# Hoisting the first sequence's layer-norm prologue out of the guarded and unguarded program bodies on ScalarE, VectorE and GpSimd

A Trainium2 kernel in raw Bass, reviewed for correctness before it was run.

## The reference

~~~python
import numpy as np
import jax
import jax.numpy as jnp
def _softmax(x, axis=-1):
    return jax.nn.softmax(x, axis=axis)
def _gelu(x):
    return jax.nn.gelu(x, approximate=True)
def _silu(x):
    return jax.nn.silu(x)
def _sigmoid(x):
    return jax.nn.sigmoid(x)
def _layernorm(x, axis=-1, eps=1e-05):
    m = jnp.mean(x, axis=axis, keepdims=True)
    v = jnp.var(x, axis=axis, keepdims=True)
    return (x - m) / jnp.sqrt(v + eps)
def _scatter_add(tgt, idx, src, axis=0):
    return tgt.at[idx].add(src)
def _segment_sum(src, seg, n):
    return jax.ops.segment_sum(src, seg, n)
kernel_name = 'mk_hybrid_d1_jaxref_r4_a2e620'
def setup_inputs(seed: int=0):
    np.random.seed(seed)
    _w = jnp.asarray
    def _L0_attn_a_setup():
        import jax, jax.numpy as jnp
        import numpy as np
        N_HEADS = 16
        EPS = 1e-06
        def _feature_map(x):
            return jax.nn.elu(x) + 1.0
        key = jax.random.key(seed)
        k1, k2, k3 = jax.random.split(key, 3)
        B, S, D = (1, 512, 256)
        x = jax.random.normal(k1, (B, S, D), dtype=jnp.float32)
        causal_mask = jnp.tril(jnp.ones((S, S), dtype=bool))[None, None]
        W_qkv = jax.random.normal(k2, (D, 3 * D), dtype=jnp.float32) / np.sqrt(D)
        W_out = jax.random.normal(k3, (D, D), dtype=jnp.float32) / np.sqrt(D)
        return {'x': x, 'causal_mask': causal_mask, 'W_qkv': W_qkv, 'W_out': W_out}
    _L0_attn_a_in = _L0_attn_a_setup()
    def _L0_attn_b_setup():
        import jax, jax.numpy as jnp
        import numpy as np
        import math
        B, S, DIM = (2, 512, 256)
        H, KVH = (16, 4)
        HD = DIM // H
        WINDOW = 64
        ROPE_BASE = 10000.0
        EPS = 1e-06
        def _rms_norm(v):
            return v * jax.lax.rsqrt(jnp.mean(v * v, axis=-1, keepdims=True) + EPS)
        def _rope_tables(seqlen, dtype):
            inv_freq = 1.0 / ROPE_BASE ** (jnp.arange(0, HD, 2, dtype=jnp.float32) / HD)
            t = jnp.arange(seqlen, dtype=jnp.float32)
            freqs = jnp.outer(t, inv_freq)
            return (jnp.cos(freqs).astype(dtype)[None, None], jnp.sin(freqs).astype(dtype)[None, None])
        def _apply_rotary(v, cos, sin):
            half = v.shape[-1] // 2
            v1, v2 = (v[..., :half], v[..., half:])
            return jnp.concatenate((v1 * cos + v2 * sin, -v1 * sin + v2 * cos), axis=-1)
        key = jax.random.key(seed)
        ks = jax.random.split(key, 6)
        s = 0.02
        return {'x': jax.random.normal(ks[0], (B, S, DIM), jnp.float32), 'Wq': jax.random.normal(ks[1], (DIM, DIM), jnp.float32) * s, 'Wk': jax.random.normal(ks[2], (KVH * HD, DIM), jnp.float32) * s, 'Wv': jax.random.normal(ks[3], (KVH * HD, DIM), jnp.float32) * s, 'Wo': jax.random.normal(ks[4], (DIM, DIM), jnp.float32) * s, 'q_gain': jnp.ones((H,), jnp.float32), 'pair_mix': jnp.tile(jnp.eye(2, dtype=jnp.float32), (H // 2, 1, 1)) + 0.01 * jax.random.normal(ks[5], (H // 2, 2, 2), jnp.float32)}
    _L0_attn_b_in = _L0_attn_b_setup()
    def _L0_ffn_setup():
        import jax, jax.numpy as jnp
        import numpy as np
        EPS = 1e-05
        def _quantize(W):
            gamma = jnp.mean(jnp.abs(W))
            return jnp.clip(jnp.round(W / (gamma + EPS)), -1.0, 1.0)
        key = jax.random.key(seed)
        k_x, k_w1, k_b1, k_w2, k_b2 = jax.random.split(key, 5)
        n_embd = 256
        d_ff = 4 * n_embd
        B, S = (4, 1024)
        bound1 = 1.0 / np.sqrt(n_embd)
        bound2 = 1.0 / np.sqrt(d_ff)
        x = jax.random.normal(k_x, (B, S, n_embd), dtype=jnp.float32)
        W1 = jax.random.uniform(k_w1, (d_ff, n_embd), jnp.float32, -bound1, bound1)
        b1 = jax.random.uniform(k_b1, (d_ff,), jnp.float32, -bound1, bound1)
        W2 = jax.random.uniform(k_w2, (n_embd, d_ff), jnp.float32, -bound2, bound2)
        b2 = jax.random.uniform(k_b2, (n_embd,), jnp.float32, -bound2, bound2)
        return {'x': x, 'W1': W1, 'b1': b1, 'W2': W2, 'b2': b2}
    _L0_ffn_in = _L0_ffn_setup()
    _d = {'L0_attn_a_x': _L0_attn_a_in['x'], 'L0_attn_a_causal_mask': _L0_attn_a_in['causal_mask'], 'L0_attn_a_W_qkv': _L0_attn_a_in['W_qkv'], 'L0_attn_a_W_out': _L0_attn_a_in['W_out'], 'L0_attn_b_Wq': _L0_attn_b_in['Wq'], 'L0_attn_b_Wk': _L0_attn_b_in['Wk'], 'L0_attn_b_Wv': _L0_attn_b_in['Wv'], 'L0_attn_b_Wo': _L0_attn_b_in['Wo'], 'L0_attn_b_q_gain': _L0_attn_b_in['q_gain'], 'L0_attn_b_pair_mix': _L0_attn_b_in['pair_mix'], 'L0_ffn_W1': _L0_ffn_in['W1'], 'L0_ffn_b1': _L0_ffn_in['b1'], 'L0_ffn_W2': _L0_ffn_in['W2'], 'L0_ffn_b2': _L0_ffn_in['b2']}
    _x0 = _d['L0_attn_a_x']
    _d['L0_attn_a_x'] = jax.random.normal(jax.random.fold_in(jax.random.key(seed), 1), (32, 512, 256), dtype=_x0.dtype)
    del _x0
    return _d
def reference(L0_attn_a_x, L0_attn_a_causal_mask, L0_attn_a_W_qkv, L0_attn_a_W_out, L0_attn_b_Wq, L0_attn_b_Wk, L0_attn_b_Wv, L0_attn_b_Wo, L0_attn_b_q_gain, L0_attn_b_pair_mix, L0_ffn_W1, L0_ffn_b1, L0_ffn_W2, L0_ffn_b2):
    def _L0_attn_a_ref(x, causal_mask, W_qkv, W_out):
        import jax, jax.numpy as jnp
        import numpy as np
        N_HEADS = 16
        EPS = 1e-06
        def _feature_map(x):
            return jax.nn.elu(x) + 1.0
        B, S, D = x.shape
        H = N_HEADS
        hd = D // H
        qkv = x @ W_qkv
        q, k, v = jnp.split(qkv, 3, axis=-1)
        def to_heads(t):
            return t.reshape(B, S, H, hd).transpose(0, 2, 1, 3)
        q, k, v = (to_heads(q), to_heads(k), to_heads(v))
        phi_q = _feature_map(q)
        phi_k = _feature_map(k)
        k_cum = jnp.cumsum(phi_k, axis=2)
        kv = jnp.einsum('bhsi,bhsj->bhsij', phi_k, v)
        kv_cum = jnp.cumsum(kv, axis=2)
        numer = jnp.einsum('bhsi,bhsij->bhsj', phi_q, kv_cum)
        denom = jnp.einsum('bhsi,bhsi->bhs', phi_q, k_cum) + EPS
        attn_out = numer / denom[..., None]
        attn_out = attn_out.transpose(0, 2, 1, 3).reshape(B, S, D)
        return attn_out @ W_out
    def _L0_attn_b_ref(x, Wq, Wk, Wv, Wo, q_gain, pair_mix):
        import jax, jax.numpy as jnp
        import numpy as np
        import math
        B, S, DIM = (2, 512, 256)
        H, KVH = (16, 4)
        HD = DIM // H
        WINDOW = 64
        ROPE_BASE = 10000.0
        EPS = 1e-06
        def _rms_norm(v):
            return v * jax.lax.rsqrt(jnp.mean(v * v, axis=-1, keepdims=True) + EPS)
        def _rope_tables(seqlen, dtype):
            inv_freq = 1.0 / ROPE_BASE ** (jnp.arange(0, HD, 2, dtype=jnp.float32) / HD)
            t = jnp.arange(seqlen, dtype=jnp.float32)
            freqs = jnp.outer(t, inv_freq)
            return (jnp.cos(freqs).astype(dtype)[None, None], jnp.sin(freqs).astype(dtype)[None, None])
        def _apply_rotary(v, cos, sin):
            half = v.shape[-1] // 2
            v1, v2 = (v[..., :half], v[..., half:])
            return jnp.concatenate((v1 * cos + v2 * sin, -v1 * sin + v2 * cos), axis=-1)
        bsz, seqlen, dim = x.shape
        q = (x @ Wq.T).reshape(bsz, seqlen, H, HD).transpose(0, 2, 1, 3)
        k = (x @ Wk.T).reshape(bsz, seqlen, KVH, HD).transpose(0, 2, 1, 3)
        v = (x @ Wv.T).reshape(bsz, seqlen, KVH, HD).transpose(0, 2, 1, 3)
        q = _rms_norm(q)
        k = _rms_norm(k)
        cos, sin = _rope_tables(seqlen, q.dtype)
        q = _apply_rotary(q, cos, sin)
        k = _apply_rotary(k, cos, sin)
        q = q * q_gain.astype(q.dtype)[None, :, None, None]
        rep = H // KVH
        k_full = jnp.repeat(k, rep, axis=1)
        v_full = jnp.repeat(v, rep, axis=1)
        pos = jnp.arange(seqlen)
        mask = (pos[:, None] >= pos[None, :]) & (pos[:, None] - pos[None, :] < WINDOW)
        scale = 1.0 / math.sqrt(HD)
        scores = jnp.einsum('bhqd,bhkd->bhqk', q, k_full) * scale
        scores = jnp.where(mask[None, None], scores, jnp.finfo(scores.dtype).min)
        att = jax.nn.softmax(scores, axis=-1)
        y = jnp.einsum('bhqk,bhkd->bhqd', att, v_full)
        yp = y.reshape(bsz, H // 2, 2, seqlen, HD)
        y = jnp.einsum('bpitd,poi->bpotd', yp, pair_mix.astype(y.dtype)).reshape(bsz, H, seqlen, HD)
        out = y.transpose(0, 2, 1, 3).reshape(bsz, seqlen, dim) @ Wo.T
        return out
    def _L0_ffn_ref(x, W1, b1, W2, b2):
        import jax, jax.numpy as jnp
        import numpy as np
        EPS = 1e-05
        def _quantize(W):
            gamma = jnp.mean(jnp.abs(W))
            return jnp.clip(jnp.round(W / (gamma + EPS)), -1.0, 1.0)
        Wq1 = _quantize(W1)
        Wq2 = _quantize(W2)
        h = jax.nn.relu(jnp.einsum('bsd,fd->bsf', x, Wq1) + b1)
        out = jnp.einsum('bsf,df->bsd', h, Wq2) + b2
        return out
    x = L0_attn_a_x
    x = x + _L0_attn_a_ref(_layernorm(x, axis=-1), L0_attn_a_causal_mask, L0_attn_a_W_qkv, L0_attn_a_W_out)
    x = x + _L0_ffn_ref(_layernorm(x, axis=-1), L0_ffn_W1, L0_ffn_b1, L0_ffn_W2, L0_ffn_b2)
    x = x + _L0_attn_b_ref(_layernorm(x, axis=-1), L0_attn_b_Wq, L0_attn_b_Wk, L0_attn_b_Wv, L0_attn_b_Wo, L0_attn_b_q_gain, L0_attn_b_pair_mix)
    x = x + _L0_ffn_ref(_layernorm(x, axis=-1), L0_ffn_W1, L0_ffn_b1, L0_ffn_W2, L0_ffn_b2)
    return x
_drawn_inputs = setup_inputs
def setup_inputs(seed=0):
    import zlib
    import numpy as np
    out = dict(_drawn_inputs(seed))
    spreads = {'L0_attn_b_q_gain': (1.0, 0.6)}
    factors = {'L0_attn_b_Wq': 8.0,
     'L0_attn_b_Wk': 8.0,
     'L0_attn_b_Wv': 8.0,
     'L0_attn_b_Wo': 8.0,
     'L0_attn_b_pair_mix': 8.0,
     'L0_ffn_b1': 8.0,
     'L0_ffn_b2': 8.0}
    for name, (base, spread) in spreads.items():
        noise = np.random.default_rng([zlib.crc32(name.encode()), seed]).standard_normal(out[name].shape)
        drawn = base * np.exp(spread * noise) if base else spread * noise
        out[name] = jnp.asarray(drawn.astype(out[name].dtype))
    for name, factor in factors.items():
        out[name] = (out[name] * factor).astype(out[name].dtype)
    return out
~~~

## The kernel before

This version passed the check below.

Parts that the change does not touch are left out, as marked.

~~~python
from contextlib import ExitStack
import numpy as np
import concourse.bass as bass
from concourse import mybir
ALU = mybir.AluOpType
ACT = mybir.ActivationFunctionType
X = mybir.AxisListType.X
F32 = mybir.dt.float32
F32R = mybir.dt.float32r
BF16 = mybir.dt.bfloat16
P = 128
NSEQ, S, D = 32, 512, 256
NT = S // P
KB = D // P
H, HD = 16, 16
HB = H // KB
HV = HD + 1
VW = 2 * HD
FF = 4 * D
FB = FF // P
KVH = 4
REP = H // KVH
W = 64
NBL = S // W
QK = (H + KVH) * HD
NB = QK + KVH * HD
LN_EPS, A_EPS, RMS_EPS, Q_EPS = 1e-5, 1e-6, 1e-6, 1e-5
MASKED = -1e30
BR = 32
ROOT_SCALE = 0.375
UPS, DOWNS = 5, 4
ROOT_GUESS = 0x5F3759DF
SAFE_SCORE = 40.0
_WIDTHS = dict(ident=P, causal=P, heads=HB * HV, parity=2, qodd=P, qodd_rows=2 * P, qfirst_rows=2 * P, hot=2 * W,
# ... lines 35 to 39 left out
NCONST = _at
def constants():
# ... lines 42 to 52 left out
    put("qodd", np.where(np.tile(odd.T, (2, 1)), 0.0, MASKED))
# ... lines 54 to 66 left out
def build(nc, x, w_qkv, w_out, w_b, wo_b, gain, mix, w1, b1, w2, b2, const, out):
    with ExitStack() as ctx:
        def sb(name, shape, dt=F32):
            return ctx.enter_context(nc.sbuf_tensor(name, shape, dt))
        def sem(name):
            return ctx.enter_context(nc.semaphore(name))
        cst = sb("cst", [P, NCONST])
        C = {n: cst[:, a:b] for n, (a, b) in COL.items()}
# ... lines 75 to 98 left out
        wide_f, wide_i = sb("wide_f", [P, 2]), sb("wide_i", [P, 1], mybir.dt.int32)
        x0, x1, x2, x3 = (sb(f"x{n}", [P, NT, D]) for n in range(4))
        class Norm:
            def __init__(self, n):
# ... lines 103 to 116 left out
                self.lo = sem(n + "lo_ready")
        at, ff = Norm("at_"), Norm("ff_")
        f_r = sb("f_r", [P, 2, S])
        f_hh = sb("f_hh", [P, 2, S], F32R)
# ... lines 121 to 154 left out
        Q = [ctx.enter_context(nc.psum_tensor(f"Q{n}", [P, S], F32)) for n in range(4)]
        HID = [ctx.enter_context(nc.psum_tensor(f"HID{n}", [P, S], F32)) for n in range(2)]
        Y = [ctx.enter_context(nc.psum_tensor(f"Y{n}", [P, S], F32)) for n in range(2)]
# ... lines 158 to 185 left out
        AT_HID = (HID[0], HID[0])
        A_SCORES = B_SCORES = (Q[3], Q[0], Q[1], HID[1])
        ONE_HID, TWO_HID = (HID[0], HID[0]), (HID[0], HID[1])
        def turn_bank(t, j):
            return Q[3] if j and t == 0 else Q[2]
        QK_ORDER = (2, 3, 0, 1)
# ... lines 192 to 194 left out
        N_LOADS = 10
        N_PREPARED = 1
# ... lines 197 to 226 left out
        def _(sp):
            sp.dma_start(gains[:, 0:H], gain.partition_broadcast(P)).then_inc(gain_in, 16)
            def load(a):
                if needed(a * NT):
                    sp.wait_ge(a_out, a * NT)
                src = x[a] if isinstance(a, int) else x[bass.ds(a, 1)].rearrange("o s d -> (o s) d")
                sp.dma_start(x0[:], src.rearrange("(t p) d -> p t d", p=P)).then_inc(x_in, 16)
            load(0)
            sp.dma_start(cst[:], const).then_inc(loaded_first, 16)
# ... lines 236 to 272 left out
        def _(pe):
# ... lines 274 to 297 left out
            def at_half(turn, hf, own, carry):
                if turn is None:
                    return
                if hf:
                    pe.wait_ge(at.lo, turn * 2 + 1)
                elif own is not None:
                    pe.wait_ge(f_act, own * FB + 3)
                else:
                    pe.wait_ge(f_act, (carry + 1) * FB)
                norm_half(at, turn, hf, HID[0])
            def f_norm(turn):
                if needed(turn * FB):
# ... lines 310 to 319 left out
            def f_up(turn, fb, at_turn=None, banks=TWO_HID):
# ... lines 321 to 324 left out
                if fb == (UPS - 2 if banks is ONE_HID else UPS - 1) and at_turn is not None:
                    pe.wait_ge(at.lo, at_turn * 2 + 2)
                if banks is ONE_HID:
                    if fb:
# ... lines 329 to 368 left out
            def norm_for_b(s):
                if s.b > 0:
                    pe.wait_ge(b_ex, s.b * 2 * NBL)
                norm_transpose(at, second_turn(s.b), Q)
            def norm_for_a(s):
                pe.wait_ge(a_sm, (s.a + 1) * 16)
                norm_transpose(at, first_turn(s.next_a), Q)
            def qk(a, j, b_done=None):
                if a is None:
                    return
                m = QK_ORDER[j]
                if j == 0:
                    pe.wait_ge(at.lo, first_turn(a) * 2 + 2)
                    if b_done is not None:
                        pe.wait_ge(b_ex, (b_done + 1) * 2 * NBL)
                if j >= 2:
                    pe.wait_ge(a_rq_s, a * 4 + j - 1)
                three(Q[j % 2][:], lambda k: (wqkv_h[:, k, m * P:(m + 1) * P], wqkv_l[:, k, m * P:(m + 1) * P]),
                      lambda k: (at.xh[:, k, :], at.xl[:, k, :]), KB).then_inc(a_qk, 1)
            def qkv(b, t, a_done):
                if b is None:
                    return
                if t == 0:
                    pe.wait_ge(at.lo, second_turn(b) * 2 + 2)
                    pe.wait_ge(a_sm, a_done * 16)
                if t >= 2:
                    pe.wait_ge(b_v_s, b * NT + t - 1)
                three(Q[t % 2][:, 0:NB],
                      lambda k: (at.xh[:, k, t * P:(t + 1) * P], at.xl[:, k, t * P:(t + 1) * P]),
                      lambda k: (wb_h[:, k, :], wb_l[:, k, :]), KB).then_inc(b_qkv, 1)
            def program(guarded):
                def phase1(s):
# ... lines 401 to 412 left out
                    def values(pair):
# ... lines 414 to 416 left out
                        for half in range(2):
                            t = 2 * pair + half
                            mm = three(Q[2 + pair][:, half * D:(half + 1) * D],
                                       lambda k: (at.xh[:, k, t * P:(t + 1) * P], at.xl[:, k, t * P:(t + 1) * P]),
                                       lambda k: (wqkv_h[:, k, 2 * D:], wqkv_l[:, k, 2 * D:]), KB,
                                       start=(half == 0), loose=True)
# ... lines 423 to 564 left out
                def phase2(s):
# ... lines 566 to 746 left out
                    project(3)
                norm_transpose(at, 0, Q)
                qk(0, 0)
                qk(0, 1)
# ... lines 751 to 753 left out
        def _(act):
            def round_first():
                act.wait_ge(loaded_first, 32)
                act.activation(wqkv_h[:], st_a[:, 0:KB * 3 * D].rearrange("p (k n) -> p k n", k=KB), ACT.Copy).then_inc(rounded, 1)
            def round_rest():
# ... lines 759 to 762 left out
                act.activation(wob_h[:], mixed, ACT.Copy).then_inc(rounded, 1)
            def norm_hi(n, turn, banks, halves=range(2)):
                for hf in halves:
                    act.wait_ge(n.turned, turn * 2 + hf + 1)
                    act.activation(n.xh[:, :, hf * D:(hf + 1) * D],
                                   banks[hf][:, :].rearrange("p (k n) -> p k n", k=KB), ACT.Copy).then_inc(n.hi, 1)
            def f_norm(turn):
                if needed(turn * FB):
                    act.wait_ge(f_h, turn * FB)
                norm_hi(ff, turn, HID)
            def f_relu(turn, fb, banks=TWO_HID):
                act.wait_ge(f_h, turn * FB + fb + 1)
# ... lines 775 to 787 left out
            def norm_for_b(s, banks, halves=range(2)):
                done = NSEQ if s.a is None else s.a + 1
                act.wait_ge(a_qk, done * 4)
                act.wait_ge(a_vp, done * 2)
                norm_hi(at, second_turn(s.b), banks, halves)
            def norm_for_a(s, banks, halves=range(2)):
                if s.b is not None:
                    act.wait_ge(b_qkv, (s.b + 1) * NT)
                else:
                    act.wait_ge(a_qk, (s.a + 1) * 4)
                    act.wait_ge(a_vp, (s.a + 1) * 2)
                norm_hi(at, first_turn(s.next_a), banks, halves)
            def raw(b, t):
                if b is None:
# ... lines 802 to 811 left out
            def program(guarded):
# ... lines 813 to 891 left out
                def phase2(s):
# ... lines 893 to 895 left out
                        if turn is not None:
                            f_relu(turn, fb, ONE_HID)
                    def own_norm(half):
                        if own is not None:
                            if half == 0 and needed(own * FB):
                                act.wait_ge(f_h, own * FB)
                            norm_hi(ff, own, AT_HID, (half,))
                    def next_norm(half):
                        if s.next_a is not None:
                            norm_for_a(s, AT_HID, (half,))
                    def stack_hi(t):
                        act.wait_ge(b_qr_s, b * NT + t + 1)
                        if needed(b * NT + t - 1):
                            act.wait_ge(b_t, b * 8 + 2 * t - 2)
                        act.activation(b_qs[:, t % 2, :, 0, :], b_qr[:, t % 2, 0:H, :], ACT.Copy).then_inc(b_hi, 1)
                        act.activation(b_ks[:, t % 2, 0], b_qr[:, t % 2, H:, :].unsqueeze(2).broadcast_to([P, KVH, 2, HD]),
                                       ACT.Copy).then_inc(b_hi, 1)
                    def evacuate_q(t):
                        if t == 0 and needed(b * NT):
                            for group in b_s:
                                act.wait_ge(group, b * NT)
                        act.wait_ge(b_t, b * 8 + 2 * t + 1)
                        act.activation(b_qT[:, 2 * t:2 * t + 2, :].rearrange("p e (r q) -> p r e q", r=REP),
                                       turn_bank(t, 0)[:, :].rearrange("p (r e q) -> p r e q", r=REP, e=2), ACT.Copy).then_inc(b_te, 1)
                    def evacuate_k(t):
                        act.wait_ge(b_t, b * 8 + 2 * t + 2)
                        act.activation(b_kT[:, :, t * P:(t + 1) * P],
                                       turn_bank(t, 1)[:, 0:2 * P].rearrange("p (m n) -> p m n", m=2), ACT.Copy).then_inc(b_te, 1)
                    def exps(t):
                        j = b * NT + t
                        if needed(j):
                            act.wait_ge(b_o, j * KVH)
                        for g in range(KVH):
                            act.wait_ge(b_s[g], j + 1)
                            act.activation(b_p[:, g, :], B_SCORES[g][:, :], ACT.Exp).then_inc(b_ex, 1)
                    def evacuate_numer(t):
                        act.wait_ge(b_o, (b * NT + t + 1) * KVH)
                        if needed(b * NT + t):
                            act.wait_ge(b_nt, b * NT + t)
                        act.activation(b_nT.rearrange("p r (e q) -> p r e q", e=2),
                                       Q[3][:, :].rearrange("p (e r q) -> p r e q", e=2, r=REP), ACT.Copy).then_inc(b_ne, 1)
                    def y_hi(t):
                        act.wait_ge(b_t2, b * NT + t + 1)
                        if needed(b * NT + t):
                            act.wait_ge(b_pp, b * NT + t)
                        act.activation(b_yh[:], Q[2][:, 0:D].rearrange("p (k n) -> p k n", k=2), ACT.Copy).then_inc(b_h2, 1)
                    if b is None:
                        alone(own, carry, False)
                        norm_for_a(s, Q)
                        return
                    relu(5)
                    if s.a is not None:
                        raw(b, 2)
                    stack_hi(0)
                    if s.a is not None:
                        raw(b, 3)
                    evacuate_q(0)
                    evacuate_k(0)
                    relu(6)
                    exps(0)
                    stack_hi(1)
                    relu(7)
                    evacuate_numer(0)
                    evacuate_q(1)
                    own_norm(0)
                    evacuate_k(1)
                    own_norm(1)
                    stack_hi(2)
                    y_hi(0)
                    exps(1)
                    relu(0)
                    evacuate_q(2)
                    evacuate_numer(1)
                    stack_hi(3)
                    evacuate_k(2)
                    relu(1)
                    y_hi(1)
                    exps(2)
                    relu(2)
                    evacuate_q(3)
                    evacuate_numer(2)
                    next_norm(0)
                    evacuate_k(3)
                    exps(3)
                    next_norm(1)
                    y_hi(2)
                    evacuate_numer(3)
                    relu(3)
                    y_hi(3)
                    relu(4)
                round_first()
                norm_hi(at, 0, Q)
                round_rest()
                steps(act, phase1, phase2)
            both_ways(act, program)
        @block.vector
        def _(dve):
            dve.wait_ge(gain_in, 16)
            dve.tensor_reduce(wide_f[:, 0:1], gains[:, 0:H], X, ALU.max, apply_absolute_value=True).then_inc(setup, 1)
            dve.wait_ge(setup, 1)
            dve.tensor_scalar(wide_f[:, 1:2], wide_f[:, 0:1], SAFE_SCORE / HD ** 0.5, None, ALU.is_le).then_inc(setup, 1)
            dve.wait_ge(setup, 2)
            dve.tensor_scalar(wide_i[:], wide_f[:, 1:2], -1.0, 1.0, ALU.mult, ALU.add).then_inc(prepared, 1)
            def prepare_first():
                dve.wait_ge(loaded_first, 32)
                dve.wait_ge(rounded, 1)
                dve.tensor_tensor(wqkv_l[:], st_a[:, 0:KB * 3 * D].rearrange("p (k n) -> p k n", k=KB), wqkv_h[:],
                                  ALU.subtract).then_inc(prepared, 1)
            def mix_weights():
                dve.wait_ge(loaded, 16 * N_LOADS)
                for i in range(2):
                    dve.tensor_scalar(mixed[:, i, :], st_wo[:, 0, :], mixc[:, i:i + 1], None, ALU.mult).then_inc(setup, 1)
                dve.wait_ge(setup, 4)
                for i in range(2):
                    dve.scalar_tensor_tensor(out=mixed[:, i, :], in0=st_wo[:, 1, :], scalar=mixc[:, 2 + i:3 + i],
                                             in1=mixed[:, i, :], op0=ALU.mult, op1=ALU.add).then_inc(setup, 1)
            def weight_sums(j):
                dve.wait_ge(loaded, 16 * N_LOADS)
                for half in range(2):
                    dve.tensor_reduce(gsum[:, 2 * j + half:2 * j + half + 1], st_ffn[j][half], X, ALU.add,
                                      apply_absolute_value=True).then_inc(abs_sums, 1)
            def low_weights():
                dve.wait_ge(rounded, 4)
                for hi, lo, src in ((wout_h, wout_l, st_a[:, KB * 3 * D:KB * 4 * D].rearrange("p (k n) -> p k n", k=KB)),
                                    (wb_h, wb_l, st_wb.rearrange("p (k n) -> p k n", k=KB)), (wob_h, wob_l, mixed)):
                    dve.tensor_tensor(lo[:], src, hi[:], ALU.subtract).then_inc(prepared, 1)
                dve.wait_ge(prepared, 5)
            def thresholds():
                dve.wait_ge(setup_pe, 1)
                dve.tensor_scalar(thr[:, 0:2], Y[0][:, 0:2], 1.0 / (FF * D), Q_EPS, ALU.mult, ALU.add).then_inc(setup, 1)
                dve.wait_ge(setup, 7)
                dve.tensor_scalar(thr[:, 2:4], thr[:, 0:2], -0.5, None, ALU.mult).then_inc(setup, 1)
                dve.wait_ge(setup, 8)
                dve.tensor_scalar(thr[:, 0:2], thr[:, 0:2], 0.5, None, ALU.mult).then_inc(thr_set, 1)
            def small_tables():
                dve.wait_ge(ones_set, 5)
                dve.tensor_copy(b2r[:], b2f[:].unsqueeze(1).broadcast_to([4 * BR, 2, D])).then_inc(prepared, 1)
                dve.wait_ge(prepared, 6)
                for low in (slice(BR, 2 * BR), slice(3 * BR, 4 * BR)):
                    dve.tensor_tensor(b2r[low], b2f[low].unsqueeze(1).broadcast_to([BR, 2, D]), b2r[low], ALU.subtract).then_inc(prepared, 1)
                dve.tensor_copy(ident_b[:], ident).then_inc(prepared, 1)
                dve.tensor_copy(ident_r[:], ident).then_inc(prepared, 1)
                dve.tensor_scalar(neg_ident[:], ident, -1.0, None, ALU.mult).then_inc(prepared, 1)
                dve.tensor_copy(qfirst_rows[:], C["qfirst_rows"].rearrange("p (m k) -> p m k", m=2)).then_inc(prepared, 1)
                dve.tensor_copy(qodd_rows[:], C["qodd_rows"].rearrange("p (m k) -> p m k", m=2)).then_inc(prepared, 1)
                dve.tensor_copy(hot[:], C["hot"].rearrange("p (m q) -> p m q", m=2)).then_inc(prepared, 1)
                dve.tensor_copy(qmask[:], C["qodd"]).then_inc(prepared, 1)
                dve.tensor_scalar(share[:], ones_f[0:4 * BR, :], 1.0 / BR, None, ALU.mult).then_inc(prepared, 1)
                dve.tensor_scalar(gains[:, 0:H], gains[:, 0:H], HD ** -0.5 * ROOT_SCALE, None, ALU.mult).then_inc(prepared, 1)
            def norm_stats(n, turn, src, tiles):
                if tiles[0] == 0 and needed(turn * NT):
                    dve.wait_ge(n.stats, turn * NT)
                    dve.wait_ge(n.ready, turn)
                    dve.wait_ge(n.normed, turn * NT)
                for t in tiles:
                    dve.bn_stats(n.st[:, t, :], src[:, t, :]).then_inc(n.bn, 1)
                for t in tiles:
                    dve.wait_ge(n.bn, turn * NT + t + 1)
                    dve.sem_inc(dve_gate)
                    dve.bn_aggr(n.mv[:, t, :], n.st[:, t, :]).then_inc(n.stats, 1)
            def norm_apply(n, turn, src):
                dve.wait_ge(n.ready, turn + 1)
                if needed(turn * 2):
                    dve.wait_ge(n.turned, turn * 2)
                for t in range(NT):
                    dve.tensor_scalar(n.xn[:, t, :], src[:, t, :], n.mv[:, t, 0:1], n.rstd[:, t:t + 1],
                                      ALU.subtract, ALU.mult).then_inc(n.normed, 1)
            def norm_lo(n, turn, banks, halves=range(2)):
                for hf in halves:
                    dve.wait_ge(n.hi, turn * 2 + hf + 1)
                    dve.tensor_tensor(n.xl[:, :, hf * D:(hf + 1) * D], banks[hf][:, :].rearrange("p (k n) -> p k n", k=KB),
                                      n.xh[:, :, hf * D:(hf + 1) * D], ALU.subtract).then_inc(n.lo, 1)
            def f_lo_part(turn, fb):
                if turn is not None:
                    dve.wait_ge(f_act, turn * FB + fb + 1)
                    if needed(turn * FB + fb - 1):
                        dve.wait_ge(f_w2, turn * FB + fb - 1)
                    dve.tensor_tensor(f_hl[:, fb % 2, :], f_r[:, fb % 2, :], f_hh[:, fb % 2, :], ALU.subtract).then_inc(f_lo, 1)
            def f_apply(turn, src):
                if turn is not None:
                    norm_apply(ff, turn, src)
            def f_norm_lo(turn):
                if turn is not None:
                    norm_lo(ff, turn, HID)
            def f_finish(turn, src, dst):
                if turn is not None:
# ... lines 1082 to 1093 left out
            def stats_for_b(s):
                dve.wait_ge(f_out, 2 * (first_turn(s.b) + 1))
                norm_stats(at, second_turn(s.b), x2, range(NT))
            def stats_for_a(s):
                dve.wait_ge(x_in, (s.next_a + 1) * 16)
                norm_stats(at, first_turn(s.next_a), x0, range(NT))
            def alone(own, src, carry, finish, stats, apply, lo, last):
                f_apply(own, src)
# ... lines 1102 to 1118 left out
            def program(guarded):
                def phase1(s):
# ... lines 1121 to 1131 left out
                    def next_apply():
                        if s.b is not None:
                            norm_apply(at, turn_b, x2)
                    def next_norm_lo(half):
                        if s.b is not None:
                            norm_lo(at, turn_b, AT_HID, (half,))
                    def phi(j):
                        dve.wait_ge(a_rq_s, a * 4 + j + 1)
# ... lines 1140 to 1182 left out
                    def residual(ch):
                        dve.wait_ge(a_p, a * NT + ch + 1)
                        if ch == 0 and carry is not None:
                            dve.wait_ge(f_out, (carry + 1) * 2)
                        dve.tensor_tensor(x1[:, ch, :], Q[2][:, 0:D], x0[:, ch, :], ALU.add).then_inc(a_out, 1)
                    def f1_stats(ch):
                        dve.wait_ge(a_out, a * NT + ch + 1)
                        norm_stats(ff, first_turn(a), x1, [ch])
                    if a is None:
                        if s.last:
                            alone(own, x3, None, None, None, None, None, True)
                            finish_second(s)
                        else:
                            alone(own, x3, carry, lambda: finish_first(s), lambda: stats_for_b(s),
                                  lambda: norm_apply(at, turn_b, x2), lambda: norm_lo(at, turn_b, Q), False)
                        return
                    low(5)
# ... lines 1200 to 1252 left out
                def phase2(s):
# ... lines 1254 to 1259 left out
                    def own_norm_lo(half):
                        if own is not None:
                            norm_lo(ff, own, AT_HID, (half,))
                    def next_stats():
                        if s.next_a is not None:
                            stats_for_a(s)
                    def next_apply():
                        if s.next_a is not None:
                            norm_apply(at, turn_a, x0)
                    def next_norm_lo(half):
                        if s.next_a is not None:
                            norm_lo(at, turn_a, AT_HID, (half,))
                    def sums(t):
                        dve.wait_ge(b_sq_s, b * NT + t + 1)
# ... lines 1274 to 1345 left out
                        dve.wait_ge(b_nt, b * NT + t + 1)
                        dve.reciprocal(b_den[:], o[:, :, HD]).then_inc(b_dn, 1)
                        dve.wait_ge(b_dn, b * NT + t + 1)
                        if needed(b * NT + t):
                            dve.wait_ge(b_t2, b * NT + t)
                        dve.tensor_tensor(b_y[:].rearrange("p (h j) -> p h j", j=HD), o[:, :, 0:HD],
                                          b_den[:].unsqueeze(2).broadcast_to([P, H, HD]), ALU.mult).then_inc(b_yn, 1)
                    def y_lo(t):
                        dve.wait_ge(b_h2, b * NT + t + 1)
                        dve.tensor_tensor(b_yl[:], Q[2][:, 0:D].rearrange("p (k n) -> p k n", k=2), b_yh[:],
                                          ALU.subtract).then_inc(b_l2, 1)
                    def residual(t):
                        dve.wait_ge(b_pp, b * NT + t + 1)
                        if t == 0 and needed(b * 16):
                            dve.wait_ge(stored, b * 16)
                        dve.tensor_tensor(x3[:, t, :], Q[2][:, 0:D], x2[:, t, :], ALU.add).then_inc(b_out, 1)
                    def f2_stats(t):
                        dve.wait_ge(b_out, b * NT + t + 1)
                        norm_stats(ff, second_turn(b), x3, [t])
                    if b is None:
                        alone(own, x1, None, None, lambda: stats_for_a(s), lambda: norm_apply(at, turn_a, x0),
                              lambda: norm_lo(at, turn_a, Q), False)
                        return
                    sums(0)
                    cosines(0)
                    roots(0)
                    sums(1)
                    rotate(0)
                    cosines(1)
                    norm_qk(0)
                    rotate(1)
                    sums(2)
                    stack_lo(0)
                    sums(3)
                    low(5)
                    roots(1)
                    norm_qk(1)
                    if guarded:
                        maxima(0)
                        maxima(1)
                    low(6)
                    cosines(2)
                    stack_lo(1)
                    own_apply()
                    low(7)
                    rotate(2)
                    own_norm_lo(0)
                    if guarded:
                        maxima(2)
                        maxima(3)
                    norm_qk(2)
                    normalise(0)
                    finish_second(s)
                    own_norm_lo(1)
                    cosines(3)
                    y_lo(0)
                    stack_lo(2)
                    rotate(3)
                    residual(0)
                    norm_qk(3)
                    low(0)
                    f2_stats(0)
                    next_stats()
                    normalise(1)
                    low(1)
                    if guarded:
                        maxima(4)
                        maxima(5)
                    y_lo(1)
                    stack_lo(3)
                    residual(1)
                    next_apply()
                    low(2)
                    f2_stats(1)
                    next_norm_lo(0)
                    if guarded:
                        maxima(6)
                        maxima(7)
                    normalise(2)
                    next_norm_lo(1)
                    y_lo(2)
                    residual(2)
                    f2_stats(2)
                    normalise(3)
                    low(3)
                    y_lo(3)
                    low(4)
                    residual(3)
                    f2_stats(3)
                dve.wait_ge(x_in, 16)
                norm_stats(at, 0, x0, range(NT))
                prepare_first()
                norm_apply(at, 0, x0)
                norm_lo(at, 0, Q)
                mix_weights()
                weight_sums(0)
                steps(dve, phase1, phase2)
            both_ways(dve, program)
        @block.gpsimd
        def _(pool):
            pool.memset(ones_f[:], 1.0).then_inc(ones_set, 1)
            pool.memset(mhalf[:], -0.5).then_inc(ones_set, 1)
            pool.memset(gains[:, H:], ROOT_SCALE).then_inc(ones_set, 1)
            pool.memset(a_v[:, :, :, HD:HV], 1.0)
            pool.memset(a_v[:, :, :, HV:VW], 0.0).then_inc(ones_set, 1)
            pool.memset(b_v[:, :, :, HD:HV], 1.0)
            pool.memset(b_v[:, :, :, HV:VW], 0.0).then_inc(ones_set, 1)
            def quantise():
                pool.wait_ge(thr_set, 1)
                for j, dst in enumerate((w1t, w2t)):
                    flat = dst[:].rearrange("p k n -> p (k n)")
                    for half in range(2):
                        src, part, n = st_ffn[j][half], flat[:, half * 1024:(half + 1) * 1024], 3 * (2 * j + half)
                        pool.sem_inc(pool_gate)
                        pool.tensor_scalar(part, src, thr[:, j:j + 1], None, ALU.is_gt).then_inc(quantised, 1)
                        pool.wait_ge(quantised, n + 1)
                        pool.sem_inc(pool_gate)
                        pool.tensor_scalar(src, src, thr[:, 2 + j:3 + j], None, ALU.is_lt).then_inc(quantised, 1)
                        pool.wait_ge(quantised, n + 2)
                        pool.tensor_tensor(part, part, src, ALU.subtract).then_inc(quantised, 1)
            def root(tmp, chain, start, dst, ready):
                v, y, u = tmp[:, 0, :], tmp[:, 1, :], tmp[:, 2, :]
                pool.wait_ge(chain, start + 1)
                pool.tensor_tensor(y, v, mhalf[:], ALU.pow).then_inc(chain, 1)
                pool.wait_ge(chain, start + 2)
                pool.tensor_tensor(u, y, y, ALU.mult).then_inc(chain, 1)
                pool.wait_ge(chain, start + 3)
                pool.tensor_tensor(u, u, v, ALU.mult).then_inc(chain, 1)
                pool.wait_ge(chain, start + 4)
                pool.sem_inc(pool_gate)
                pool.tensor_scalar(u, u, -0.5, 1.5, ALU.mult, ALU.add).then_inc(chain, 1)
                pool.wait_ge(chain, start + 5)
                last = pool.tensor_tensor(dst, y, u, ALU.mult)
                last.then_inc(ready, 1)
            def norm_rstd(n, turn):
                pool.wait_ge(n.stats, (turn + 1) * NT)
                if needed(turn * NT):
                    pool.wait_ge(n.normed, turn * NT)
                pool.sem_inc(pool_gate)
                pool.tensor_scalar(n.tmp[:, 0, :], n.mv[:, :, 1], 1.0, LN_EPS, ALU.mult, ALU.add).then_inc(n.chain, 1)
                root(n.tmp, n.chain, turn * 5, n.rstd[:], n.ready)
            def program(guarded):
                def phase1(s):
                    def next_rstd():
                        if s.b is not None:
                            norm_rstd(at, second_turn(s.b))
                    next_rstd()
                def phase2(s):
                    b = s.b
                    def sines(t):
                        j = b * NT + t
                        raw, dst = b_raw[:, t].rearrange("p (h j) -> p h j", j=HD), b_rsn[:, t % 2]
                        pool.wait_ge(b_raw_s, j + 1)
                        if needed(j - 1):
                            pool.wait_ge(b_rot, j - 1)
                        pool.tensor_tensor(dst[:, :, 0:HD // 2], raw[:, :, HD // 2:], table("sin", t, 0, HD // 2), ALU.mult)
                        pool.tensor_tensor(dst[:, :, HD // 2:], raw[:, :, 0:HD // 2], table("sin", t, HD // 2, HD),
                                           ALU.mult).then_inc(b_ro, 1)
                    def own_rstd():
                        if s.a is not None:
                            norm_rstd(ff, first_turn(s.a))
                    def next_rstd():
                        if s.next_a is not None:
                            norm_rstd(at, first_turn(s.next_a))
                    def second_rstd():
                        norm_rstd(ff, second_turn(b))
                    if b is None:
                        own_rstd()
                        next_rstd()
                        return
                    sines(0)
                    own_rstd()
                    sines(1)
                    sines(2)
                    sines(3)
                    next_rstd()
                    second_rstd()
                norm_rstd(at, 0)
                quantise()
                steps(pool, phase1, phase2)
            both_ways(pool, program)
def arrays_of(x, W_qkv, W_out, Wq, Wk, Wv, Wo, q_gain, pair_mix, W1, b1, W2, b2):
    wq = Wq.T.reshape(D, KVH, REP, HD).transpose(0, 2, 1, 3).reshape(D, D)
    return {
        "x": x,
        "w_qkv": W_qkv,
        "w_out": W_out.reshape(KB, 4, 2, HD, D).transpose(1, 0, 2, 3, 4).reshape(D, D),
        "w_b": np.concatenate([wq, Wk.T, Wv.T], 1),
        "wo_b": Wo.T.reshape(KVH, 2, 2, HD, D).transpose(2, 1, 0, 3, 4).reshape(2, P, D),
        "gain": q_gain.reshape(KVH, REP).T.reshape(H),
        "mix": np.repeat(pair_mix.reshape(KVH, 2, 4).transpose(1, 0, 2).reshape(H // 2, 4), HD, axis=0),
        "w1": W1.T,
        "b1": b1.reshape(FB, P).T,
        "w2": W2.T,
        "b2": b2,
        "const": constants(),
    }
def kernel(**inputs):
    import concourse.bacc as bacc
    from concourse.bass_utils import run_bass_kernel_spmd
    g = {k: np.asarray(v) for k, v in inputs.items()}
    laid = arrays_of(g["L0_attn_a_x"], g["L0_attn_a_W_qkv"], g["L0_attn_a_W_out"], g["L0_attn_b_Wq"], g["L0_attn_b_Wk"],
                     g["L0_attn_b_Wv"], g["L0_attn_b_Wo"], g["L0_attn_b_q_gain"], g["L0_attn_b_pair_mix"],
                     g["L0_ffn_W1"], g["L0_ffn_b1"], g["L0_ffn_W2"], g["L0_ffn_b2"])
    nc = bacc.Bacc("TRN2", target_bir_lowering=False, num_devices=1)
    arrays = {f"in_{n}": np.ascontiguousarray(a) for n, a in laid.items()}
    aps = [nc.dram_tensor(n, a.shape, F32, kind="ExternalInput").ap() for n, a in arrays.items()]
    out = nc.dram_tensor("out", (NSEQ, S, D), F32, kind="ExternalOutput").ap()
    build(nc, *aps, out)
    r = run_bass_kernel_spmd(nc, [arrays], core_ids=[0])
    return r.results[0]["out"]
~~~

## The change

The kernel emits its main program twice, with and without the score-maximum guard, and PE, ScalarE, VectorE and GpSimd each pick one copy through `both_ways`. The first sequence's statistics, normalisation, rounding and high/low split are the same in both copies. They are moved ahead of the branch on the scalar, vector and pool engines. That emits them once and lets them start before the branch is decided, while the rest of the weight preparation and the steady-state steps stay inside.

~~~diff
--- before.py
+++ after.py
@@ -982,12 +982,12 @@
                     evacuate_numer(3)
                     relu(3)
                     y_hi(3)
                     relu(4)
-                round_first()
-                norm_hi(at, 0, Q)
                 round_rest()
                 steps(act, phase1, phase2)
+            round_first()
+            norm_hi(at, 0, Q)
             both_ways(act, program)
         @block.vector
         def _(dve):
             dve.wait_ge(gain_in, 16)
@@ -1432,15 +1432,15 @@
                     low(4)
                     residual(3)
                     f2_stats(3)
                 dve.wait_ge(x_in, 16)
-                norm_stats(at, 0, x0, range(NT))
-                prepare_first()
-                norm_apply(at, 0, x0)
-                norm_lo(at, 0, Q)
                 mix_weights()
                 weight_sums(0)
                 steps(dve, phase1, phase2)
+            norm_stats(at, 0, x0, range(NT))
+            prepare_first()
+            norm_apply(at, 0, x0)
+            norm_lo(at, 0, Q)
             both_ways(dve, program)
         @block.gpsimd
         def _(pool):
             pool.memset(ones_f[:], 1.0).then_inc(ones_set, 1)
@@ -1519,11 +1519,11 @@
                     sines(2)
                     sines(3)
                     next_rstd()
                     second_rstd()
-                norm_rstd(at, 0)
                 quantise()
                 steps(pool, phase1, phase2)
+            norm_rstd(at, 0)
             both_ways(pool, program)
 def arrays_of(x, W_qkv, W_out, Wq, Wk, Wv, Wo, q_gain, pair_mix, W1, b1, W2, b2):
     wq = Wq.T.reshape(D, KVH, REP, HD).transpose(0, 2, 1, 3).reshape(D, D)
     return {
~~~

## The check

The check is the build for the chip, then a run in the instruction-level simulator with its race detector on. The run must end, and the outputs must be finite and agree with the reference within bounds. The ways it can end:

A. it passes
B. a data race: two accesses to the same memory (SBUF, PSUM or DRAM) that nothing orders, a PSUM bank conflict among them
C. a semaphore race: a wait that different increments can meet, or an increment or clear that is not ordered with a wait and can change what the wait sees
D. deadlock or hang: instructions wait on each other for ever, whether the build finds the cycle, the simulator stops, or the run times out
E. NaN or inf turns up in an output or on the way
F. wrong values: finite, but they differ from the reference by more than the check allows
G. a read of memory that was never written or still holds another tile's data, or an access out of bounds
H. the build refuses the kernel: no space, an operand or instruction that the hardware rules do not allow, or a check of the builder such as low-precision accumulation
I. the chip stops the program with an error

## The review, before the run

**x0, first read on VectorE (least trusted place).** SP writes `x0` in `load(0)`: `sp.dma_start(x0[:], ...).then_inc(x_in, 16)`. Before the change, VectorE ran `dve.wait_ge(x_in, 16)` and then `norm_stats(at, 0, x0, range(NT))`, both inside `program`. The change moves `norm_stats`, `prepare_first`, `norm_apply` and `norm_lo` ahead of `both_ways(dve, program)`. The wait stays behind as the first line of the program body, so in execution order it now follows all of them.

Nothing inside `norm_stats` replaces it. Its waits on `n.stats`, `n.ready` and `n.normed` sit under `needed(turn * NT)`, which concerns earlier turns and should be false for turn 0. Its first real instruction is `dve.bn_stats(n.st[:, t, :], src[:, t, :])`. The `n.bn` waits come later and count VectorE's own work. `stats_for_a` and `stats_for_b` wait on their source, but turn 0 calls `norm_stats` directly.

**Other possible ordering for that read.** VectorE's only earlier outside wait is `dve.wait_ge(gain_in, 16)`. SP issues the `gains` DMA before `load(0)`, so its semaphore says nothing about the later transfer. The two `setup` waits are VectorE's own. `loaded_first` is waited on only in `prepare_first`, after the statistics, and `load(0)` increments `x_in`, not `loaded_first`. No path of semaphores leads from the x0 DMA to `bn_stats`.

**Timing.** The gain transfer is 128 × 16 floats, 8 KiB, so mostly the roughly 2 µs fixed cost that the Trainium skill's "DMA: Bandwidth & Descriptors" gives. Three tiny VectorE operations follow. x0 is 512 × 256 × 4 = 512 KiB, about 1.2 µs of movement on top of that fixed cost, and it is issued after the gains. The read probably falls while the write is in flight. Even if timing were kind, the pair is unordered. The four `bn_stats` can read NaN-filled or partly written rows, and `norm_apply` reads x0 with no `x_in` wait either.

**Which report comes first.** The race detector should object to the DMA write of x0 against the VectorE read. A finite check or an unwritten-memory check could fire on the same instruction if the simulator applies DMA bytes late.

**ScalarE move.** `round_first` carries `act.wait_ge(loaded_first, 32)`. `norm_hi(at, 0, Q)` waits on `n.turned` 1 and 2. Both waits travelled with the code. Safe.

**GpSimd move.** `norm_rstd(at, 0)` waits `n.stats >= NT` = 4, which VectorE's four `bn_aggr` supply. `mhalf` is set by an earlier Pool memset. The `chain` wait on the later `tensor_scalar` precedes the `pow`, as before. Safe.

**Deadlock.** PE still runs `norm_transpose(at, 0, Q)` inside `program`, after its branch. The branch needs `wide_i`, which VectorE produces with the first `prepared` increment before any moved code. VectorE then waits for `rounded` 1, `at.ready` 1 and `at.hi`. These come from ScalarE, from Pool, and from ScalarE after PE's transposes. PE does not need VectorE to reach its branch first. No cycle is visible.

**Semaphore counts.** `prepared` still goes 1 from `wide_i` and 2 from `prepare_first`, then the low weights to 5. `setup` stays at 2 until `mix_weights`, and the later waits on it at 4, 6, 7 and 8 are unchanged. `rounded` still starts with `round_first`. Each moved block executes once in either branch, so totals match.

**PSUM, layout, dtypes, numerics.** Q[0] and Q[1] for turn 0 keep the PE, ScalarE, VectorE order through `turned`, `hi` and `lo`. Shapes, dtypes and arithmetic are unchanged.

Chances: A 2%, B 73%, C 2%, D 3%, E 9%, F 2%, G 8%, H 1%, I 0%.

Forecast: B

## The result

The version failed with a data race.

~~~text
RaceCondition: Single-core race (core 0)
READ(x0) without proper synchronization with prior op WRITE(x0) that updates x_loaded to 16, but this READ only waited on x_loaded >= 0. The prior op is SDMA packets on HWDGE queue of SP (qSPDynamicHW) engines 0,1,2,3,4,5,6,7,8,9,10,11,12,13,14,15 (#1 on engine 0).
Prior Instruction I-53 :  SP DMACopy out=[dt.float32@x0_set:[[1024, 128], [256, 4], [1, 256]]] in=[dt.float32@in_x_set:[[256, 128], [32768, 4], [1, 256]]] queue=qSPDynamicHW mode=Copy oob_is_err=True cce_op=AluOpType.bypass single_packet=False ant_dge_precooked=True  update:S[x_loaded]+=16
Current Instruction I-10733 : DVE BNStats out=[dt.float32@at_st_set:[[24, 128], [1, 6]]] in=[dt.float32@x0_set:[[1024, 128], [1, 256]]]  update:S[at_bn_stats_done]++1
~~~

## The repair

A later version passed the same check. Against the failing version:

~~~diff
--- before.py
+++ after.py
@@ -1426,22 +1426,22 @@
                     y_lo(2)
                     residual(2)
                     f2_stats(2)
                     normalise(3)
                     low(3)
                     y_lo(3)
                     low(4)
                     residual(3)
                     f2_stats(3)
-                dve.wait_ge(x_in, 16)
                 mix_weights()
                 weight_sums(0)
                 steps(dve, phase1, phase2)
+            dve.wait_ge(x_in, 16)
             norm_stats(at, 0, x0, range(NT))
             prepare_first()
             norm_apply(at, 0, x0)
             norm_lo(at, 0, Q)
             both_ways(dve, program)
         @block.gpsimd
         def _(pool):
             pool.memset(ones_f[:], 1.0).then_inc(ones_set, 1)
             pool.memset(mhalf[:], -0.5).then_inc(ones_set, 1)
~~~

## Which parts matter

Each of these was run through the same check:

- only the part of the repair at lines 1435 to 1435 (from `dve.wait_ge(x_in, 16)`) of the failing version: failed with a data race, as before
- only the part of the repair at lines 1439 to 1439 (from `norm_stats(at, 0, x0, range(NT))`) of the failing version: passed the check

## Why

**The fault.** SP fills `x0` in `load(0)` with `sp.dma_start(x0[:], ...).then_inc(x_in, 16)`. VectorE's only wait for that transfer before its first use was `dve.wait_ge(x_in, 16)`. In the version before, that line opened the tail of `program`, directly above `norm_stats(at, 0, x0, range(NT))`.

The change carried `norm_stats`, `prepare_first`, `norm_apply` and `norm_lo` out to the lines above `both_ways(dve, program)` and left the wait in the body. `program` runs only when `both_ways` emits it, so in execution order the wait now follows all four moved calls, which it used to precede.

**Order of events on VectorE.**
1. It waits for `gain_in` at 16, reduces the gains, and passes its two `setup` waits.
2. It enters `norm_stats` for turn 0 and issues `dve.bn_stats(n.st[:, t, :], src[:, t, :])` with `src` equal to `x0`.
3. Only later, inside `program`, does it reach `dve.wait_ge(x_in, 16)`.

Nothing in steps 1 and 2 orders the read after the transfer. `gain_in` belongs to a different DMA, `setup` counts VectorE's own work, and the waits at the head of `norm_stats` stand under `needed(turn * NT)` and name only norm semaphores.

**The message.** It pairs the SP `DMACopy` into `x0_set` with a `BNStats` on DVE that reads `x0_set` and updates `at_bn_stats_done`. The semaphore it calls `x_loaded` is the one the code holds as `x_in`, since it is the update attached to that DMA. "only waited on x_loaded >= 0" means that VectorE had made no effective wait on it, where 16 was needed. The message prints no tile offset. In code order the first such read is `t` equal to 0.

`norm_apply(at, 0, x0)` reads the same tile with no `x_in` wait either. It does come after the `loaded_first` wait in `prepare_first`, which counts two other loads, both issued by SP after `x0`. The run stopped at the earlier read, so nothing shows how the checker would have judged this one.

**The repair.** It deletes the wait inside `program` and adds the same wait above the hoisted `norm_stats`. The runs of the parts separate the two:
- Deleting the inner wait alone still failed with the same kind of race.
- Adding `dve.wait_ge(x_in, 16)` before `norm_stats` alone passed.

So the added line is the whole cure. It makes VectorE hold until the load has counted to 16, which puts the write ahead of `bn_stats`, of `norm_apply`, and of everything VectorE later does with `x0` for the first sequence. This is a real ordering and not a way round the checker.

The deletion is tidying: with the outer wait in place, the inner one asks for a value already reached. The ScalarE and GpSimd moves are untouched by the repair, and the passing version keeps them.

**Not settled.** The race detector stopped the run, so nothing shows whether the simulator's `bn_stats` would have met unwritten bytes, or how far the output would have been off. `both_ways` and `needed` are among the lines left out, so their exact behaviour is inferred from how they are called.

## On a chip

Yes. VectorE would be free to take statistics of `x0` before the load had landed, so the first sequence could be normalised with statistics of stale or partly written rows, depending on timing. This rests on the code and on the Trainium skill's "DMA: Bandwidth & Descriptors", which says that only the full count of 16 means all data has landed; no chip run is shown.

## The review in hindsight

The review was right, and the step that decided it was to follow the wait rather than the moved calls: "The wait stays behind as the first line of the program body, so in execution order it now follows all of them." It then closed off the substitutes one by one (`gain_in`, `setup`, `loaded_first`, the `needed` guards) and found no path from the load to `bn_stats`. The tool named that same pair of accesses.

It also ranked the possible reports sensibly, putting the race detector ahead of a finite check or an unwritten-memory check. Its clearance of the ScalarE and GpSimd moves agrees with the repaired version, which keeps both and passes. No real flaw stands out.

## What to carry to other kernels

When code is hoisted out of a branch or a function body, list every wait that stood above it in the old place and check that each one the moved code needs moved with it or still runs earlier. A wait written as a bare statement beside a call is easily left behind, while a wait inside the helper travels with it, as `round_first` and `norm_rstd` did here. A wait on an earlier DMA's semaphore, as `gain_in` was here, should not be taken as a substitute: it says nothing about the later transfer.
